# A change to a kernel

A Trainium2 kernel in raw Bass. Each change is traced through the code before it is run; then its result is given, and at the end why.

## The inputs

From the reference program:

~~~python
kernel_name = 'mk_adaln_ffn_d1_seqx_r8_dcd929'
_drawn_inputs = setup_inputs
def setup_inputs(seed: int=0):
    np.random.seed(seed)
    _w = jnp.asarray
    def _rec_inputs():
        import jax
        import jax.numpy as jnp
        _rk = jax.random.key(seed)
        x = -1.394e-06 + 0.9999 * jax.random.normal(jax.random.fold_in(_rk, 1), (32, 32, 256), jnp.float32)
        _lenS = 32 - jax.random.randint(jax.random.fold_in(_rk, 7), (32,), 0, max(1, 32 // 4) + 1, jnp.int32)
        _lenS2 = 32 - jax.random.randint(jax.random.fold_in(_rk, 8), (32,), 0, max(1, 32 // 4) + 1, jnp.int32)
        cond_2048 = -0.00499425 + 1.0058 * jax.random.normal(jax.random.fold_in(_rk, 11), (32, 256), jnp.float32)
        return (x, cond_2048)
    x, cond_2048 = _rec_inputs()
    def _L0_cond_setup():
        import jax, jax.numpy as jnp
        import numpy as np
        B, T, D = (16, 128, 256)
        key = jax.random.key(seed)
        k0, k1, k2, k3 = jax.random.split(key, 4)
        scale = 1.0 / np.sqrt(D)
        return {'initial_state': jax.random.normal(k0, (B, D), jnp.float32), 'inputs': jax.random.normal(k1, (B, T, D), jnp.float32), 'W_ih': jax.random.normal(k2, (D, 3 * D), jnp.float32) * scale, 'W_hh': jax.random.normal(k3, (D, 3 * D), jnp.float32) * scale, 'b_ih': jnp.zeros((3 * D,), jnp.float32), 'b_hh': jnp.zeros((3 * D,), jnp.float32)}
    _L0_cond_all = _L0_cond_setup()
    _L0_cond_in = {k: v for k, v in _L0_cond_all.items() if k in ('W_ih', 'W_hh', 'b_ih', 'b_hh')}
    del _L0_cond_all
    def _L0_ffn_setup():
        import jax, jax.numpy as jnp
        import numpy as np
        B, S, D_IN, D_OUT = (4, 256, 256, 256)
        EPS = 1e-10
        key = jax.random.key(seed)
        kx, kw, kb = jax.random.split(key, 3)
        x = jax.random.normal(kx, (B, S, D_IN), dtype=jnp.float32)
        weight = jax.random.normal(kw, (D_OUT, D_IN), dtype=jnp.float32) * 0.02
        bias = jax.random.normal(kb, (D_OUT,), dtype=jnp.float32) * 0.02
        return {'x': x, 'weight': weight, 'bias': bias}
    _L0_ffn_all = _L0_ffn_setup()
    _L0_ffn_in = {k: v for k, v in _L0_ffn_all.items() if k in ('weight', 'bias')}
    del _L0_ffn_all
    return {'x': x, 'cond_2048': cond_2048, 'L0_cond_W_ih': _L0_cond_in['W_ih'], 'L0_cond_W_hh': _L0_cond_in['W_hh'], 'L0_cond_b_ih': _L0_cond_in['b_ih'], 'L0_cond_b_hh': _L0_cond_in['b_hh'], 'L0_ffn_weight': _L0_ffn_in['weight'], 'L0_ffn_bias': _L0_ffn_in['bias']}
def setup_inputs(seed=0):
    import zlib
    import numpy as np
    out = dict(_drawn_inputs(seed))
    spreads = {'L0_cond_b_ih': (0.0, 0.558), 'L0_cond_b_hh': (0.0, 0.8)}
    factors = {'L0_ffn_bias': 2.782}
    for name, (base, spread) in spreads.items():
        noise = np.random.default_rng([zlib.crc32(name.encode()), seed]).standard_normal(out[name].shape)
        drawn = base * np.exp(spread * noise) if base else spread * noise
        out[name] = jnp.asarray(drawn.astype(out[name].dtype))
    for name, factor in factors.items():
        out[name] = (out[name] * factor).astype(out[name].dtype)
    return out
~~~

## The kernel

This version passes the check below.

~~~python
from contextlib import ExitStack
import concourse.bass as bass
from concourse import mybir
F32 = mybir.dt.float32
ALU = mybir.AluOpType
ACT = mybir.ActivationFunctionType
P = 128
B, T, D = 32, 32, 256
BLOCKS = P // B
BW = D // BLOCKS
HALVES = 2
HW = BW // HALVES
GATES = 3
GROUP = BLOCKS
GROUPS = T // GROUP
RING = 2 * GROUP
LOOPS = T // RING - 2
EPS = 1e-10
LAST = GROUPS - 1
BANK = 512
FLAG_STEP = 2
SIDES = 3
PREPARE = 2
ROUNDS = (T - FLAG_STEP - 1) // RING
BIASES = 2 * GATES * BW
WARM = 1
BIAS_BANK = 1, 1
def gru_projection_kernel(nc, xT, x_rows, h0, w_ih, w_hh, w_hz, gate_biases, w_out, b_out, y_rows):
    with ExitStack() as ctx:
        def sb(name, shape):
            return ctx.enter_context(nc.sbuf_tensor(name, shape, F32))
        def pb(name, banks=1):
            return ctx.enter_context(nc.psum_tensor(name, [P, banks * BANK], F32))
        def sem(name):
            return ctx.enter_context(nc.semaphore(name))
        wi = sb("wi", [P, HALVES, BLOCKS, GATES * BW])
        wh = sb("wh", [P, HALVES, BLOCKS, 2 * BW])
        wh_z = sb("wh_z", [P, HALVES, BLOCKS, BW])
        wt = sb("wt", [P, HALVES, D])
        w_above = sb("w_above", [P, HALVES, D])
        w_ternary = sb("w_ternary", [P, HALVES, D])
        w_delta = sb("w_delta", [P, HALVES, D])
        w_abs = sb("w_abs", [P, HALVES, D])
        x_in = sb("x_in", [P, RING, HALVES, B])
        x_res = sb("x_res", [P, 2, D])
        y = sb("y", [P, 2, D])
        last_x = sb("last_x", [P, BW])
        last_bias = sb("last_bias", [P, BW])
        last_res = sb("last_res", [P, BW])
        last_y = sb("last_y", [P, BW])
        h_init = sb("h_init", [P, BW])
        factors = sb("factors", [P, BW, 2])
        addends = sb("addends", [P, BW, 2])
        states = sb("states", [P, BW, 2])
        hT_init = sb("hT_init", [P, HALVES, B])
        hT = sb("hT", [P, HALVES, RING, B])
        bias_row = ctx.enter_context(nc.sbuf_tensor("bias_row", [1, BLOCKS * BIASES], F32))
        biases = sb("biases", [P, 2, GATES, BW])
        gate_bias = sb("gate_bias", [P, GATES, BW])
        inputs = sb("inputs", [P, 2, GATES + 1, BW, 2])
        out_bias = sb("out_bias", [P, D])
        zeros = sb("zeros", [P, D])
        ones = sb("ones", [P, P])
        n_pre = sb("n_pre", [P, BW, 2])
        abs_sum = sb("abs_sum", [P, 1])
        above = sb("above", [P, 1])
        below = sb("below", [P, 1])
        minus_scale = sb("minus_scale", [P, 1])
        table = sb("table", [P, 1])
        ps_all = [pb(f"ps_gates{i}", GATES).rearrange("p (g w) -> p g w", g=GATES) for i in range(2)]
        ps_gates = [g[:, :, 0:2 * BW] for g in ps_all]
        ps_sums = [g[:, :, 1::2] for g in ps_gates]
        ps_r, ps_z, ps_n = ([g[:, k, :] for g in ps_sums] for k in range(GATES))
        ps_biases = ps_all[BIAS_BANK[0]][:, BIAS_BANK[1], 2 * BW:]
        ps_in = pb("ps_in")[:, 0:GATES * BW]
        ps_y = pb("ps_y")[:, 0:D]
        s_x = [sem(f"s_x{i}") for i in range(2)]
        s_res = [sem(f"s_res{i}") for i in range(2)]
        s_wi = [sem(f"s_wi{c}") for c in range(HALVES)]
        s_wh = [sem(f"s_wh{c}") for c in range(HALVES)]
        s_wz = sem("s_wz")
        s_wo = sem("s_wo")
        s_h0 = sem("s_h0")
        s_bias = sem("s_bias")
        s_biasp = sem("s_biasp")
        s_spread = sem("s_spread")
        s_obias = sem("s_obias")
        s_last_in = sem("s_last_in")
        s_last_res = sem("s_last_res")
        s_last_y = sem("s_last_y")
        s_stored = sem("s_stored")
        s_const = sem("s_const")
        s_flags = sem("s_flags")
        s_gbias = sem("s_gbias")
        s_gi = sem("s_gi")
        s_inputs = sem("s_inputs")
        s_seed = sem("s_seed")
        s_yseed = sem("s_yseed")
        s_rp = sem("s_rp")
        s_zp = sem("s_zp")
        s_rn = sem("s_rn")
        s_u = sem("s_u")
        s_addends = [sem(f"s_addends{c}") for c in range(HALVES)]
        s_npre = sem("s_npre")
        s_h = sem("s_h")
        s_hT = sem("s_hT")
        s_yp = sem("s_yp")
        s_y = sem("s_y")
        s_wt = sem("s_wt")
        s_abs = sem("s_abs")
        s_sum = sem("s_sum")
        block = ctx.enter_context(nc.Block())
        def peeled(t, *steps):
            return isinstance(t, int) and t in steps
        def known_below(t, bound):
            return isinstance(t, int) and t < bound
        def input_bank(t):
            return ps_y[:, 0:GATES * BW] if peeled(t, 1) else ps_in
        @block.sync
        def _(sp):
            def packed(rows):
                return rows.rearrange("b (j e) -> j b e", j=BLOCKS)
            def load_x(g, slot):
                sp.dma_start(x_in[:, slot * GROUP:(slot + 1) * GROUP, :, :].rearrange("p t c b -> p (t c b)"),
                             xT[:, bass.ds(g * GROUP * BW, GROUP * BW)]).then_inc(s_x[slot], 16)
            def load_residual(g, slot):
                sp.dma_start(x_res[:, slot, :], x_rows[bass.ds(g * P, P), :]).then_inc(s_res[slot], 16)
            def store(g, slot):
                sp.dma_start(y_rows[bass.ds(g * P, P), :], y[:, slot, :]).then_inc(s_stored, 16)
            load_x(0, 0)
            sp.dma_start(wi[:, 0].rearrange("p j n -> p (j n)"), w_ih[:, 0, :]).then_inc(s_wi[0], 16)
            sp.dma_start(wh[:, 0].rearrange("p j n -> p (j n)"), w_hh[:, 0, :]).then_inc(s_wh[0], 16)
            sp.wait_ge(s_wi[0], 16)
            sp.dma_start(wt[:, :, :], w_out).then_inc(s_wo, 16)
            load_x(1, 1)
            sp.dma_start(out_bias[:, :], b_out.to_broadcast([P, D])).then_inc(s_obias, 16)
            def period(g, slot, first=False, last=False):
                if not first:
                    sp.wait_ge(s_y, g - 1)
                    store(g - 2, slot)
                if not last:
                    sp.wait_ge(s_gi, (g + 1) * GROUP)
                    load_x(g + 2, slot)
                if not first:
                    sp.wait_ge(s_stored, 16 * (g - 1))
                load_residual(g, slot)
            for g in range(2):
                period(g, g, first=True)
            sp.dma_start(last_x[:, :], packed(x_rows[T * B - B:, :])).then_inc(s_last_in, 16)
            sp.dma_start(last_bias[:, :], b_out.rearrange("a (j e) -> j a e", j=BLOCKS)
                         .to_broadcast([BLOCKS, B, BW])).then_inc(s_last_in, 16)
            with sp.Fori(1, GROUPS // 2 - 1) as i:
                for slot in range(2):
                    period(2 * i + slot, slot)
            for g in range(GROUPS - 2, GROUPS):
                period(g, g % 2, last=True)
            sp.wait_ge(s_y, LAST)
            store(LAST - 1, (LAST - 1) % 2)
            sp.wait_ge(s_y, LAST + 1)
            sp.dma_start(y_rows[LAST * P:T * B - B, :], y[0:P - B, LAST % 2, :]).then_inc(s_stored, 16)
            sp.wait_ge(s_y, LAST + 2)
            sp.dma_start(packed(y_rows[T * B - B:, :]), last_y[:, :]).then_inc(s_stored, 16)
            sp.wait_ge(s_stored, 16 * (GROUPS + 1))
        @block.scalar
        def _(act):
            act.dma_start(bias_row[:, :], gate_biases.rearrange("j a n -> a (j n)")).then_inc(s_bias, 16)
            act.dma_start(h_init[:, :], h0).then_inc(s_h0, 16)
            act.dma_start(wi[:, 1].rearrange("p j n -> p (j n)"), w_ih[:, 1, :]).then_inc(s_wi[1], 16)
            act.dma_start(wh[:, 1].rearrange("p j n -> p (j n)"), w_hh[:, 1, :]).then_inc(s_wh[1], 16)
            act.dma_start(wh_z[:, :].rearrange("p c j n -> p c (j n)"), w_hz).then_inc(s_wz, 16)
            act.wait_ge(s_const, 1)
            act.activation(table[:, :], zeros[:, 0:1], ACT.Sigmoid)
            def seed(s):
                act.activation(ps_sums[s % 2], inputs[:, s % 2, 1:, :, 1], ACT.Copy).then_inc(s_seed, 1)
            def seed_y():
                act.activation(ps_y, out_bias[:, :], ACT.Copy).then_inc(s_yseed, 1)
            def step(t, s, rounds):
                act.wait_ge(s_rp, t + 1)
                act.activation(inputs[:, s % 2, 0, :, 0], ps_r[s % 2], ACT.Sigmoid).then_inc(s_rn, 1)
                act.wait_ge(s_zp, t + 1)
                act.activation(factors[:, :, 1], ps_z[s % 2], ACT.Sigmoid, scale=-1.0).then_inc(s_u, 1)
                for c in range(HALVES):
                    act.wait_ge(s_npre, HALVES * t + c + 1)
                    act.activation(addends[:, c * HW:(c + 1) * HW, 0], n_pre[:, c * HW:(c + 1) * HW, 1],
                                   ACT.Tanh).then_inc(s_addends[c], 1)
                if not peeled(t, T - 1):
                    act.wait_ge(s_inputs, t + 2)
                    if not known_below(t, 1):
                        act.wait_ge(s_u, t)
                    seed(s + 1)
                if known_below(t, 1):
                    act.wait_ge(s_wo, 16)
                    act.activation(w_abs[:, :, :], wt[:, :, :], ACT.Abs, accum_out=abs_sum[:, :]).then_inc(s_abs, 1)
                if peeled(t, FLAG_STEP + 1):
                    act.wait_ge(s_obias, 16)
                    act.wait_ge(s_flags, 7)
                    seed_y()
                elif s % GROUP == 2 and not known_below(t, GROUP):
                    act.wait_ge(s_y, 2 * rounds + s // GROUP)
                    seed_y()
            act.wait_ge(s_flags, 6)
            act.wait_ge(s_inputs, 1)
            seed(0)
            for t in range(RING):
                step(t, t, 0)
            with act.Fori(1, LOOPS + 1) as i:
                for k in range(RING):
                    step(RING * i + k, k, i)
            for t in range(T - RING, T):
                step(t, t % RING, t // RING)
        @block.tensor
        def _(pe):
            def tiles(bank, stationary, w, c0, c1, start=False, stop=True, seeded=True):
                for j in range(BLOCKS):
                    done = pe.matmul(bank[j * B:(j + 1) * B, :], stationary, w[:, j, c0:c1],
                                     start=start, stop=stop, tile_position=(0, j * B), skip_group_check=seeded)
                return done
            def input_product(t, s, rounds):
                if s % GROUP == 0:
                    pe.wait_ge(s_x[s // GROUP % 2], 16 * (rounds + 1))
                if not known_below(t, 2):
                    pe.wait_ge(s_inputs, t)
                for c in range(HALVES):
                    if known_below(t, 1):
                        pe.wait_ge(s_wi[c], 16)
                    done = tiles(input_bank(t), x_in[:, s % RING, c, :], wi[:, c], 0, GATES * BW,
                                 start=c == 0, stop=c == 1, seeded=False)
                done.then_inc(s_gi, 1)
            def hidden_product(t, s):
                old = hT_init[:, :, :] if known_below(t, 1) else hT[:, :, (s - 1) % RING, :]
                for c in range(HALVES):
                    pe.wait_ge(s_hT, HALVES * t + c + 1)
                    if known_below(t, 1):
                        pe.wait_ge(s_wh[c], 16)
                    if c == 0:
                        pe.wait_ge(s_seed, t + 1)
                    done = tiles(ps_r[s % 2], old[:, c], wh[:, c], BW, 2 * BW)
                done.then_inc(s_rp, 1)
                for c in range(HALVES):
                    done = tiles(ps_n[s % 2], old[:, c], wh[:, c], 0, BW)
                done.then_inc(s_rn, 1)
                if known_below(t, 1):
                    pe.wait_ge(s_wz, 16)
                for c in range(HALVES):
                    done = tiles(ps_z[s % 2], old[:, c], wh_z[:, c], 0, BW)
                done.then_inc(s_zp, 1)
            def project(slot, c):
                return pe.matmul(ps_y, hT[:, c, slot * GROUP:(slot + 1) * GROUP, :].rearrange("p t b -> p (t b)"),
                                 wt[:, c, :], start=False, stop=True, skip_group_check=True)
            def project_early(slot, c):
                for q in range(GROUP - 1):
                    done = pe.matmul(ps_y[q * B:(q + 1) * B, :], hT[:, c, slot * GROUP + q, :], wt[:, c, :],
                                     start=False, stop=True, tile_position=(0, q * B), skip_group_check=True)
                return done
            def set_flags(bank, start=True):
                pe.matmul(bank, zeros[:, 0:P], zeros[:, 0:bank.shape[1]],
                          start=start, stop=True, skip_group_check=True).then_inc(s_flags, 1)
            def step(t, s, rounds, first=None):
                hidden_product(t, s)
                if not peeled(t, T - 2, T - 1):
                    input_product(t + 2, (s + 2) % RING, rounds + (s + 2) // RING)
                if peeled(t, 1):
                    pe.wait_ge(s_inputs, 2)
                    pe.wait_ge(s_abs, 1)
                    pe.matmul(ps_y[:, 0:1], ones[:, :], abs_sum[:, :], start=True, stop=True).then_inc(s_sum, 1)
                if peeled(t, FLAG_STEP):
                    pe.wait_ge(s_wt, SIDES)
                    set_flags(ps_y)
                if peeled(t, T - 1):
                    pe.wait_ge(s_yseed, GROUPS)
                    for c in range(HALVES):
                        done = project_early(LAST % 2, c)
                    done.then_inc(s_yp, 1)
                elif s % GROUP < HALVES and not known_below(t, GROUP):
                    c = s % GROUP
                    if c == 0:
                        pe.wait_ge(s_yseed, 2 * rounds + s // GROUP)
                    if first in range(GROUP, GROUP + HALVES):
                        pe.wait_ge(s_wt, SIDES + 2 * HALVES + 2 * (c + 1))
                    done = project((s // GROUP + 1) % 2, c)
                    if c == HALVES - 1:
                        done.then_inc(s_yp, 1)
            def spread_biases():
                for j in range(BLOCKS):
                    done = pe.matmul(ps_biases[j * B:(j + 1) * B, :], ones[0:1, 0:B],
                                     bias_row[0:1, j * BIASES:(j + 1) * BIASES], start=True, stop=True,
                                     tile_position=(0, j * B), skip_group_check=True)
                done.then_inc(s_biasp, 1)
            def keep_warm():
                pe.matmul(ps_y, zeros[:, 0:P], zeros[:, :], start=True, stop=True, skip_group_check=True)
            pe.wait_ge(s_const, 1)
            for i, gates in enumerate(ps_gates):
                for k in range(GATES):
                    if (i, k) != BIAS_BANK:
                        set_flags(gates[:, k, :])
            pe.wait_ge(s_const, 2)
            pe.wait_ge(s_bias, 16)
            spread_biases()
            for _ in range(WARM):
                keep_warm()
            input_product(0, 0, 0)
            pe.wait_ge(s_spread, 1)
            set_flags(ps_gates[BIAS_BANK[0]][:, BIAS_BANK[1], :])
            input_product(1, 1, 0)
            for t in range(FLAG_STEP + 1):
                step(t, t, 0)
            with pe.Fori(0, ROUNDS) as i:
                for k in range(FLAG_STEP + 1, FLAG_STEP + 1 + RING):
                    step(RING * i + k, k % RING, i + k // RING, first=k)
            for t in range(FLAG_STEP + 1 + ROUNDS * RING, T):
                step(t, t % RING, t // RING)
            ps_last = ps_gates[T % 2][:, 0, 0:BW]
            for c in range(HALVES):
                pe.wait_ge(s_hT, HALVES * T + c + 1)
                done = tiles(ps_last, hT[:, c, (T - 1) % RING, :], wt[:, c].rearrange("p (j e) -> p j e", j=BLOCKS),
                             0, BW, start=c == 0, stop=c == 1, seeded=False)
            done.then_inc(s_last_y, 1)
        @block.vector
        def _(dve):
            halves = [slice(c * HW, (c + 1) * HW) for c in range(HALVES)]
            def take_inputs(t, s):
                dve.wait_ge(s_gi, t + 1)
                if not known_below(t, 2):
                    dve.wait_ge(s_seed, t - 1)
                dve.tensor_tensor(inputs[:, s % 2, 0:GATES, :, 1], input_bank(t).rearrange("p (g e) -> p g e", g=GATES),
                                  gate_bias[:, :, :], ALU.add).then_inc(s_inputs, 1)
            def read_out(g, rounds, slot):
                dve.wait_ge(s_yp, g + 1)
                dve.wait_ge(s_res[slot], 16 * (rounds + 1))
                dve.tensor_tensor(y[:, slot, :], ps_y, x_res[:, slot, :], ALU.add).then_inc(s_y, 1)
            def step(t, s, rounds):
                if peeled(t, *range(PREPARE, PREPARE + 2 + HALVES)):
                    prepare_w_out(t - PREPARE)
                if peeled(t, T - 1):
                    dve.wait_ge(s_last_in, 32)
                    dve.tensor_tensor(last_res[:, :], last_x[:, :], last_bias[:, :], ALU.add).then_inc(s_last_res, 1)
                dve.wait_ge(s_rn, 2 * (t + 1))
                for c, half in enumerate(halves):
                    dve.tensor_tensor_scan(n_pre[:, half, :].rearrange("p e k -> p (e k)"),
                                           ps_gates[s % 2][:, GATES - 1, c * BW:(c + 1) * BW],
                                           inputs[:, s % 2, 0, half, :].rearrange("p e k -> p (e k)"),
                                           0.0, ALU.mult, ALU.add).then_inc(s_npre, 1)
                dve.wait_ge(s_u, t + 1)
                for c, half in enumerate(halves):
                    dve.scalar_tensor_tensor(addends[:, half, 1], factors[:, half, 1], 1.0,
                                             h_init[:, half] if known_below(t, 1) else states[:, half, 1],
                                             ALU.subtract, ALU.mult, reverse0=True).then_inc(s_addends[c], 1)
                for c, half in enumerate(halves):
                    dve.wait_ge(s_addends[c], 2 * (t + 1))
                    pairs = [a[:, half, :].rearrange("p e k -> p (e k)") for a in (states, factors, addends)]
                    dve.tensor_tensor_scan(*pairs, 0.0, ALU.mult, ALU.add).then_inc(s_h, 1)
                for c, half in enumerate(halves):
                    dve.wait_ge(s_h, HALVES * t + c + 1)
                    dve.transpose(hT[:, c, s % RING, :], states[:, half, 1]).then_inc(s_hT, 1)
                if not peeled(t, T - 2, T - 1):
                    take_inputs(t + 2, s)
                if s % GROUP == HALVES - 1 and not known_below(t, GROUP):
                    slot = (s // GROUP + 1) % 2
                    read_out(2 * rounds + s // GROUP - 1, rounds - slot, slot)
            def prepare_w_out(part):
                if part == 0:
                    dve.wait_ge(s_sum, 1)
                    for side, factor, plus in ((above, 0.5, 0.5 * EPS), (below, -0.5, -0.5 * EPS), (minus_scale, -1.0, 0.0)):
                        dve.tensor_scalar(side[:, :], ps_y[:, 0:1], factor / (D * D), plus,
                                          ALU.mult, ALU.add).then_inc(s_wt, 1)
                    dve.wait_ge(s_wt, 1)
                    for c in range(HALVES):
                        dve.tensor_scalar(w_above[:, c], wt[:, c], above[:, :], None, ALU.is_gt).then_inc(s_wt, 1)
                elif part == 1:
                    for c in range(HALVES):
                        dve.wait_ge(s_wt, SIDES + c + 1)
                        dve.scalar_tensor_tensor(w_ternary[:, c], wt[:, c], below[:, :], w_above[:, c],
                                                 ALU.is_lt, ALU.subtract).then_inc(s_wt, 1)
                else:
                    c = part - 2
                    dve.wait_ge(s_wt, SIDES + 2 * HALVES)
                    dve.scalar_tensor_tensor(w_delta[:, c], w_ternary[:, c], minus_scale[:, :], wt[:, c],
                                             ALU.mult, ALU.subtract).then_inc(s_wt, 1)
                    dve.wait_ge(s_wt, SIDES + 2 * HALVES + 2 * c + 1)
                    dve.tensor_tensor(wt[:, c], wt[:, c], w_delta[:, c], ALU.add).then_inc(s_wt, 1)
            dve.memset(zeros[:, :], 0.0).then_inc(s_const, 1)
            dve.memset(ones[:, :], 1.0).then_inc(s_const, 1)
            dve.memset(factors[:, :, 0], 0.0).then_inc(s_const, 1)
            dve.wait_ge(s_biasp, 1)
            dve.tensor_copy(biases[:, :, :, :].rearrange("p i g e -> p (i g e)"), ps_biases).then_inc(s_spread, 1)
            dve.wait_ge(s_spread, 1)
            dve.tensor_tensor(gate_bias[:, 1:3, :], biases[:, 0, 1:3, :], biases[:, 1, 1:3, :], ALU.add).then_inc(s_gbias, 1)
            dve.tensor_copy(gate_bias[:, 0, :], biases[:, 0, 0, :]).then_inc(s_gbias, 1)
            for i in range(2):
                dve.tensor_copy(inputs[:, i, GATES, :, 1], biases[:, 1, 0, :]).then_inc(s_gbias, 1)
            dve.wait_ge(s_gbias, 4)
            dve.wait_ge(s_h0, 16)
            for c in range(HALVES):
                dve.transpose(hT_init[:, c, :], h_init[:, halves[c]]).then_inc(s_hT, 1)
            take_inputs(0, 0)
            take_inputs(1, 1)
            for t in range(RING):
                step(t, t, 0)
            with dve.Fori(1, LOOPS + 1) as i:
                for k in range(RING):
                    step(RING * i + k, k, i)
            for t in range(T - RING, T):
                step(t, t % RING, t // RING)
            early = slice(0, P - B)
            dve.wait_ge(s_yp, GROUPS)
            dve.wait_ge(s_res[LAST % 2], 16 * GROUPS // 2)
            dve.tensor_tensor(y[early, LAST % 2, :], ps_y[early, :], x_res[early, LAST % 2, :],
                              ALU.add).then_inc(s_y, 1)
            dve.wait_ge(s_last_y, 1)
            dve.wait_ge(s_last_res, 1)
            dve.tensor_tensor(last_y[:, :], ps_gates[T % 2][:, 0, 0:BW], last_res[:, :], ALU.add).then_inc(s_y, 1)
def _transposed(rows):
    rows = rows.reshape(BLOCKS, HALVES, HW, *rows.shape[1:])
    return rows.transpose(0, 2, 1, *range(3, rows.ndim)).reshape(P, HALVES, *rows.shape[3:])
def _by_block(w, order):
    w = w.reshape(*w.shape[:-1], GATES, BLOCKS, BW)[..., order, :, :]
    return w.swapaxes(-3, -2).reshape(*w.shape[:-3], len(order) * D)
def kernel(x, cond_2048, L0_cond_W_ih, L0_cond_W_hh, L0_cond_b_ih, L0_cond_b_hh, L0_ffn_weight, L0_ffn_bias):
    import concourse.bacc as bacc
    import numpy as np
    from concourse.bass_utils import run_bass_kernel_spmd
    x, h0, w_ih, w_hh, b_ih, b_hh, w_out, b_out = (
        np.asarray(a) for a in (x, cond_2048, L0_cond_W_ih, L0_cond_W_hh, L0_cond_b_ih, L0_cond_b_hh,
                                L0_ffn_weight, L0_ffn_bias))
    r, z, n = range(GATES)
    laid_out = {
        "xT": _transposed(x.transpose(2, 1, 0)).swapaxes(1, 2).reshape(P, T * BW),
        "x_rows": x.swapaxes(0, 1).reshape(T * B, D),
        "h0": h0.reshape(B, BLOCKS, BW).swapaxes(0, 1).reshape(P, BW),
        "w_ih": _by_block(_transposed(w_ih), [n, r, z]),
        "w_hh": _by_block(_transposed(w_hh), [n, r]),
        "w_hz": _by_block(_transposed(w_hh), [z]),
        "gate_biases": np.concatenate([_by_block(b, [n, r, z]).reshape(BLOCKS, 1, GATES * BW) for b in (b_ih, b_hh)],
                                      axis=2),
        "w_out": _transposed(w_out.T),
        "b_out": b_out.reshape(1, D),
    }
    nc = bacc.Bacc("TRN2", target_bir_lowering=False, num_devices=1)
    arrays, args = {}, []
    for name, a in laid_out.items():
        arrays[name] = np.ascontiguousarray(a)
        args.append(nc.dram_tensor(name, a.shape, mybir.dt.from_np(a.dtype), kind="ExternalInput").ap())
    y_rows = nc.dram_tensor("y_rows", (T * B, D), F32, kind="ExternalOutput").ap()
    gru_projection_kernel(nc, *args, y_rows)
    got = run_bass_kernel_spmd(nc, [arrays], core_ids=[0]).results[0]["y_rows"]
    return np.ascontiguousarray(np.asarray(got).reshape(T, B, D).swapaxes(0, 1))
~~~

## The check

Each version is built for the chip and then run in the instruction-level simulator with its race detector on. The run must end, and the outputs must be finite and agree with the reference within bounds. A version can fail by a data race, a semaphore race, a deadlock, NaN or inf, wrong values, a read of memory that it has not written, or a refusal by the build. The simulator fills memory that was never written with NaN and refuses most reads of bytes that still belong to an earlier tile.

## Change 1, to the kernel above

~~~diff
--- before.py
+++ after.py
@@ -19,6 +19,7 @@
 LAST = GROUPS - 1
 BANK = 512
 FLAG_STEP = 2
+W_READY = 9, 11
 SIDES = 3
 PREPARE = 2
 ROUNDS = (T - FLAG_STEP - 1) // RING
@@ -87,6 +88,7 @@
         s_obias = sem("s_obias")
         s_last_in = sem("s_last_in")
         s_last_res = sem("s_last_res")
+        s_res_bias = sem("s_res_bias")
         s_last_y = sem("s_last_y")
         s_stored = sem("s_stored")
         s_const = sem("s_const")
@@ -195,8 +197,11 @@
                     act.wait_ge(s_obias, 16)
                     act.wait_ge(s_flags, 7)
                     seed_y()
-                elif s % GROUP == 2 and not known_below(t, GROUP):
-                    act.wait_ge(s_y, 2 * rounds + s // GROUP)
+                elif peeled(t, T - 2):
+                    act.wait_ge(s_y, LAST)
+                    seed_y()
+                elif s % GROUP == 1 and not known_below(t, 2 * GROUP) and not peeled(t, T - 3):
+                    act.wait_ge(s_y, 2 * rounds + s // GROUP - 1)
                     seed_y()
             act.wait_ge(s_flags, 6)
             act.wait_ge(s_inputs, 1)
@@ -244,9 +249,9 @@
                 for c in range(HALVES):
                     done = tiles(ps_z[s % 2], old[:, c], wh_z[:, c], 0, BW)
                 done.then_inc(s_zp, 1)
-            def project(slot, c):
+            def project(slot, c, start=False):
                 return pe.matmul(ps_y, hT[:, c, slot * GROUP:(slot + 1) * GROUP, :].rearrange("p t b -> p (t b)"),
-                                 wt[:, c, :], start=False, stop=True, skip_group_check=True)
+                                 wt[:, c, :], start=start, stop=True, skip_group_check=True)
             def project_early(slot, c):
                 for q in range(GROUP - 1):
                     done = pe.matmul(ps_y[q * B:(q + 1) * B, :], hT[:, c, slot * GROUP + q, :], wt[:, c, :],
@@ -267,16 +272,23 @@
                     pe.wait_ge(s_wt, SIDES)
                     set_flags(ps_y)
                 if peeled(t, T - 1):
-                    pe.wait_ge(s_yseed, GROUPS)
+                    pe.wait_ge(s_yseed, GROUPS - 1)
                     for c in range(HALVES):
                         done = project_early(LAST % 2, c)
                     done.then_inc(s_yp, 1)
-                elif s % GROUP < HALVES and not known_below(t, GROUP):
-                    c = s % GROUP
+                elif peeled(t, T - GROUP, T - GROUP + 1):
+                    c = t - (T - GROUP)
+                    if c == 0:
+                        pe.wait_ge(s_y, LAST - 1)
+                    done = project((LAST - 1) % 2, c, start=c == 0)
+                    if c == HALVES - 1:
+                        done.then_inc(s_yp, 1)
+                elif s % GROUP >= GROUP - HALVES and not known_below(t, GROUP) and not peeled(t, T - 2):
+                    c = s % GROUP - (GROUP - HALVES)
                     if c == 0:
                         pe.wait_ge(s_yseed, 2 * rounds + s // GROUP)
-                    if first in range(GROUP, GROUP + HALVES):
-                        pe.wait_ge(s_wt, SIDES + 2 * HALVES + 2 * (c + 1))
+                    if first in range(2 * GROUP - HALVES, 2 * GROUP):
+                        pe.wait_ge(s_wt, W_READY[c])
                     done = project((s // GROUP + 1) % 2, c)
                     if c == HALVES - 1:
                         done.then_inc(s_yp, 1)
@@ -329,8 +341,13 @@
                 dve.wait_ge(s_res[slot], 16 * (rounds + 1))
                 dve.tensor_tensor(y[:, slot, :], ps_y, x_res[:, slot, :], ALU.add).then_inc(s_y, 1)
             def step(t, s, rounds):
-                if peeled(t, *range(PREPARE, PREPARE + 2 + HALVES)):
+                if peeled(t, *range(PREPARE, RING)):
                     prepare_w_out(t - PREPARE)
+                if peeled(t, T - GROUP):
+                    dve.wait_ge(s_obias, 16)
+                    dve.wait_ge(s_res[(LAST - 1) % 2], 16 * GROUPS // 2)
+                    dve.tensor_tensor(x_res[:, (LAST - 1) % 2, :], x_res[:, (LAST - 1) % 2, :], out_bias[:, :],
+                                      ALU.add).then_inc(s_res_bias, 1)
                 if peeled(t, T - 1):
                     dve.wait_ge(s_last_in, 32)
                     dve.tensor_tensor(last_res[:, :], last_x[:, :], last_bias[:, :], ALU.add).then_inc(s_last_res, 1)
@@ -354,30 +371,47 @@
                     dve.transpose(hT[:, c, s % RING, :], states[:, half, 1]).then_inc(s_hT, 1)
                 if not peeled(t, T - 2, T - 1):
                     take_inputs(t + 2, s)
-                if s % GROUP == HALVES - 1 and not known_below(t, GROUP):
+                if peeled(t, T - GROUP + 1):
+                    dve.wait_ge(s_res_bias, 1)
+                    read_out(LAST - 1, GROUPS // 2 - 1, (LAST - 1) % 2)
+                elif s % GROUP == GROUP - 1 and not known_below(t, GROUP) and not peeled(t, T - 1):
                     slot = (s // GROUP + 1) % 2
                     read_out(2 * rounds + s // GROUP - 1, rounds - slot, slot)
             def prepare_w_out(part):
+                def is_above(c):
+                    dve.tensor_scalar(w_above[:, c], wt[:, c], above[:, :], None, ALU.is_gt).then_inc(s_wt, 1)
+                def ternary(c):
+                    dve.scalar_tensor_tensor(w_ternary[:, c], wt[:, c], below[:, :], w_above[:, c],
+                                             ALU.is_lt, ALU.subtract).then_inc(s_wt, 1)
+                def delta(c):
+                    dve.scalar_tensor_tensor(w_delta[:, c], w_ternary[:, c], minus_scale[:, :], wt[:, c],
+                                             ALU.mult, ALU.subtract).then_inc(s_wt, 1)
+                def total(c):
+                    dve.tensor_tensor(wt[:, c], wt[:, c], w_delta[:, c], ALU.add).then_inc(s_wt, 1)
                 if part == 0:
                     dve.wait_ge(s_sum, 1)
                     for side, factor, plus in ((above, 0.5, 0.5 * EPS), (below, -0.5, -0.5 * EPS), (minus_scale, -1.0, 0.0)):
                         dve.tensor_scalar(side[:, :], ps_y[:, 0:1], factor / (D * D), plus,
                                           ALU.mult, ALU.add).then_inc(s_wt, 1)
                     dve.wait_ge(s_wt, 1)
-                    for c in range(HALVES):
-                        dve.tensor_scalar(w_above[:, c], wt[:, c], above[:, :], None, ALU.is_gt).then_inc(s_wt, 1)
+                    is_above(0)
                 elif part == 1:
-                    for c in range(HALVES):
-                        dve.wait_ge(s_wt, SIDES + c + 1)
-                        dve.scalar_tensor_tensor(w_ternary[:, c], wt[:, c], below[:, :], w_above[:, c],
-                                                 ALU.is_lt, ALU.subtract).then_inc(s_wt, 1)
+                    is_above(1)
+                    dve.wait_ge(s_wt, SIDES + 1)
+                    ternary(0)
+                elif part == 2:
+                    dve.wait_ge(s_wt, SIDES + 2)
+                    ternary(1)
+                elif part == 3:
+                    dve.wait_ge(s_wt, SIDES + 3)
+                    delta(0)
+                elif part == 4:
+                    dve.wait_ge(s_wt, W_READY[0] - 1)
+                    total(0)
                 else:
-                    c = part - 2
-                    dve.wait_ge(s_wt, SIDES + 2 * HALVES)
-                    dve.scalar_tensor_tensor(w_delta[:, c], w_ternary[:, c], minus_scale[:, :], wt[:, c],
-                                             ALU.mult, ALU.subtract).then_inc(s_wt, 1)
-                    dve.wait_ge(s_wt, SIDES + 2 * HALVES + 2 * c + 1)
-                    dve.tensor_tensor(wt[:, c], wt[:, c], w_delta[:, c], ALU.add).then_inc(s_wt, 1)
+                    delta(1)
+                    dve.wait_ge(s_wt, W_READY[1] - 1)
+                    total(1)
             dve.memset(zeros[:, :], 0.0).then_inc(s_const, 1)
             dve.memset(ones[:, :], 1.0).then_inc(s_const, 1)
             dve.memset(factors[:, :, 0], 0.0).then_inc(s_const, 1)
~~~

### Trace

1. The hunks in the diff's order.
- `W_READY = 9, 11`: constants for `s_wt`.
- `s_res_bias`: a new semaphore.
- ScalarE `step`: the steps at which `seed_y()` writes `ps_y`, and its `s_y` waits.
- `project`: gains `start`.
- TensorE `step`: the projection moves from `s % GROUP` 0 and 1 to 2 and 3. Steps 28 and 29 project with `start`, and the last wait becomes `s_yseed` 7.
- VectorE `step`: adds an `x_res` plus `out_bias` addition at step 28. `read_out` moves to `s % GROUP == 3`, with step 29 special.
- `prepare_w_out`: its work is spread over parts 0 to 5, on `w_above`, `w_ternary`, `w_delta`, `wt` and `s_wt`.

2. Constants: T=32, GROUP=4, RING=8, GROUPS=8, LAST=7, LOOPS=2, HALVES=2, SIDES=3. ROUNDS = (32-2-1)//8 = 3. ScalarE and VectorE unroll t=0..7, loop over 8..23 and unroll 24..31. TensorE unrolls t=0..2, loops with k=3..10 for i=0..2 (t=3..26), and unrolls 27..31.

3. `s_wt` counts.
- Part 0 gives 3 sides and `is_above(0)`: 4. Part 1 gives `is_above(1)`: 5, and `ternary(0)`: 6. Part 2 gives `ternary(1)`: 7. Part 3 gives `delta(0)`: 8. Part 4 gives `total(0)`: 9. Part 5 gives `delta(1)`: 10 and `total(1)`: 11.
- W_READY 9 and 11 match.
- `ternary(1)` waits only for 5, a value that `is_above(1)` supplies on the same queue. `delta(0)` waits for 6, which is `ternary(0)`. `total(0)` waits for 8.
- `delta(1)` has no explicit wait of its own. Part 4's wait for 8 precedes it and covers `ternary(1)`, the seventh increment. This closes.

4. ScalarE seeds. `peeled(t, 3)` gives seed 1. The third branch gives t=9, 13, 17, 21, 25, with t=5 stopped by `known_below(t, 2 * GROUP)` because ScalarE's t is an integer there, and t=29 stopped by `peeled(t, T - 3)`. t=30 gives the last. The total is 7, which matches TensorE's `s_yseed` wait of `GROUPS - 1`. The `s_y` waits are 1, 2, 3, 4, 5 and then 7. The counts close by themselves.

5. TensorE projections. The intended pairs are t=6 and 7, 10 and 11, up to 26 and 27, then 28 and 29, then 31. The loop body is `for k in range(FLAG_STEP + 1, FLAG_STEP + 1 + RING): step(RING * i + k, k % RING, i + k // RING, first=k)`. It is built once, for k=3..10. The branch `elif s % GROUP >= GROUP - HALVES and not known_below(t, GROUP) and not peeled(t, T - 2)` is met for k=3 (s=3), k=6, k=7 and k=10 (s=2).

6. Is k=3 kept out on the first trip, where t is 3? The guard is `not known_below(t, GROUP)`, with `known_below` returning `isinstance(t, int) and t < bound`. Inside `with pe.Fori(0, ROUNDS) as i` the value `RING * i + k` is a run-time expression, not a Python integer, so `known_below` is False. The two `peeled` tests are False likewise. The body for k=3 therefore contains a projection with c = 3 - 2 = 1, and it runs on all three trips, at t=3, 11 and 19. At t=11 it is the second half of the pair opened at t=10 (k=10 of the trip before). At t=3 there is no first half. Under the old test `s % GROUP < HALVES`, the loop's k values were 4, 5, 8 and 9, none below GROUP on the first trip.

7. What the extra projection at t=3 reads. The slot is (3//4 + 1) % 2 = 1, so the stationary operand is `hT[:, 1, 4:8, :]`. The only writer of `hT` is `dve.transpose(hT[:, c, s % RING, :], ...)`, and entries 4 to 7 are first written at VectorE steps 4 to 7. VectorE step 4 waits `s_rn` to 10, which needs TensorE's `hidden_product(4)`. That stands after the t=3 projection in TensorE's program, and the Trainium skill's TensorE page states that matmuls start and complete in program order. So the bytes are unwritten on every schedule, and they hold NaN in the simulator.

8. Could a wait stop this instruction? c is 1, so the `s_yseed` wait is skipped. `first` is 3, outside `range(6, 8)`, so the `s_wt` wait is skipped. Nothing blocks it: `hidden_product(3)` and `input_product(5)` before it have the same producers as before. It issues and accumulates NaN into all of `ps_y`, whose flags `set_flags(ps_y)` set at t=2.

9. Does the NaN survive? ScalarE's `seed_y()` at t=3 waits `s_obias` and `s_flags` 7 and overwrites `ps_y`. Nothing orders it after the stray matmul, because `s_flags` 7 comes from t=2. That is also an unordered pair on one PSUM bank. In the likely timing the stray matmul comes first: it follows the z product directly, while ScalarE still has the sigmoids, tanh and `seed(4)` to do. The NaN is thus produced before `seed_y` could race with it.

10. The stray matmul, c == HALVES - 1, also increments `s_yp`. The `read_out(0, ...)` at VectorE step 7 waits `s_yp` 1, which t=3 already met, so the read is not ordered after the t=7 projection into `ps_y`. This is a second race, later in the run.

11. Remaining places.
- At t=28 TensorE waits `s_y` 6, which `read_out` at t=27 supplies (t=7, 11, ..., 27 are six). `start=True` only for c=0 clears the bank's bits, and c=1 accumulates on all columns. No seed is needed, since `out_bias` is added to `x_res`.
- That addition waits `s_res[0]` 64, the fourth load of slot 0 (g=6), and `s_obias`. It is followed by a wait on `s_res_bias`.
- At t=30 the seed waits `s_y` 7. The flags set by the start matmul remain, so t=31's `project_early` adds to the seed.
- The new operands are all SBUF on VectorE, or PSUM written by TensorE. They are legal.

12. Weighing. The certain fault is the t=3 projection of never-written `hT[:, 1, 4:8, :]`, present on every schedule and met before the races on `ps_y` in steps 9 and 10. Because unwritten memory is filled with NaN rather than refused, it should show as NaN in the matmul's product on the way. A report as an unwritten read or as the `ps_y` race is the alternative. The forecast is failure by NaN.

Verdict before the run: it produces NaN or inf (chance of passing: 3 in 100).

### Result

The version read memory that it had not written, or went out of bounds.

~~~text
RuntimeError: Attempt to read data for sbuf tensor hT (id: 26) accessed memory that's uninitialized
~~~

## Trying a fix

Step 7 names the read behind the message about `hT`: the t=3 projection of entries 4 to 7, let in by the guard in step 6. The repair must make t=3 a Python integer on TensorE, so `known_below(t, GROUP)` excludes it while t=11 and t=19 still project.

~~~diff
--- before.py
+++ after.py
@@ -23,5 +23,5 @@
 SIDES = 3
 PREPARE = 2
-ROUNDS = (T - FLAG_STEP - 1) // RING
+ROUNDS = (T - GROUP) // RING
 BIASES = 2 * GATES * BW
 WARM = 1
@@ -315,10 +315,10 @@
             set_flags(ps_gates[BIAS_BANK[0]][:, BIAS_BANK[1], :])
             input_product(1, 1, 0)
-            for t in range(FLAG_STEP + 1):
+            for t in range(GROUP):
                 step(t, t, 0)
             with pe.Fori(0, ROUNDS) as i:
-                for k in range(FLAG_STEP + 1, FLAG_STEP + 1 + RING):
+                for k in range(GROUP, GROUP + RING):
                     step(RING * i + k, k % RING, i + k // RING, first=k)
-            for t in range(FLAG_STEP + 1 + ROUNDS * RING, T):
+            for t in range(GROUP + ROUNDS * RING, T):
                 step(t, t % RING, t // RING)
             ps_last = ps_gates[T % 2][:, 0, 0:BW]
~~~

TensorE now unrolls t=0..3, loops over 4..27 in three trips and unrolls 28..31. The pairs 6 and 7 through 26 and 27 stay whole, and k=11 takes rounds i + 1 and slot 1, as k=10 does. `s_yp` then reaches 6 at t=27, 7 at t=29 and 8 at t=31, matching the `read_out` waits. The remaining risk is a race around `ps_y` or `s_wt` that the early stop hid; the recounted waits show none. Chance of passing: 90 in 100.

The patched version passed the check.

The run confirms that unrolling t=3 on TensorE removes the stray projection and that the recounted waits hold; it was not run on a chip. The patch cures the fault and gives up nothing of the change: TensorE still unrolls eight steps and loops three trips. Setting `FLAG_STEP` to 3 would also unroll t=3, but it would shift `set_flags(ps_y)` and the first `seed_y()`; no run tested that.

## Why change 1 failed

The code's own rule decides: `known_below` excludes only steps whose t is a Python integer. The old residues 0 and 1 selected no k below `GROUP`, which kept the first trip safe.

A chip could give wrong output (not run): the stray `s_yp` increment leaves `read_out(0, ...)` unordered against the t=7 projection, and the Trainium skill's PSUM page says that two engines accessing one bank and quadrant at the same time raise `PSUM_COLLISION`, and that the colliding reads return wrong data.

The trace in hindsight. The cause was right, but the predicted symptom was not: the run stopped on an uninitialized read, not on a NaN.

Steps 6 and 7 decided it.

Step 12 is false in "unwritten memory is filled with NaN rather than refused": the message shows that the simulator refuses this read. Step 9's "The NaN is thus produced" falls with it, and so does step 8's "accumulates NaN into all of `ps_y`", since execution stopped at the read; step 9's "likely timing" was a guess. Step 9's "it follows the z product directly" is also false: `input_product(5)` stands between the two in TensorE's program, as step 8 itself says.

The run did not report the races of steps 9 and 10. They are absent from the patched version, where no projection or `s_yp` increment occurs at t=3. The seed and `s_wt` counts of steps 3 and 4 recount correctly.

To carry over. When a change moves work to other residues of a loop whose guards test for a Python integer, list every k of the run-time loop body and evaluate the first trip, since those tests are False there and exclude no iteration.
